# A change to a kernel

A Trainium2 kernel in raw Bass. Each change is traced through the code before it is run; then its result is given, and at the end why.

## The inputs

From the reference program:

~~~python
kernel_name = 'mk_xattn_seq_d1_seqx_r2_432b35'
~~~

The reference program's inputs, by name, type and shape:

~~~text
x: float32 [16, 256, 512]
ctx_1024: float32 [16, 256, 512]
fside_BxSx2_0: float32 [16, 256, 2]
fside_BxS2x2_0: float32 [16, 256, 2]
mask_BxS2_bf1: bool [16, 256]
L0_xattn_q_norm_g: float32 [512]
L0_xattn_q_norm_b: float32 [512]
L0_xattn_kv_norm_g: float32 [512]
L0_xattn_kv_norm_b: float32 [512]
L0_xattn_in_proj_w: float32 [1536, 512]
L0_xattn_in_proj_b: float32 [1536]
L0_xattn_out_proj_w: float32 [512, 512]
L0_xattn_out_proj_b: float32 [512]
L0_xattn_spatial_scale: float32 [16]
L0_xattn_spatial_offset: float32 [16]
L0_xattn_mlp_norm_g: float32 [512]
L0_xattn_mlp_norm_b: float32 [512]
L0_xattn_mlp_w1: float32 [2048, 512]
L0_xattn_mlp_b1: float32 [2048]
L0_xattn_mlp_w2: float32 [512, 2048]
L0_xattn_mlp_b2: float32 [512]
~~~

## The kernel

This version passes the check below. Parts that the changes do not touch are left out, as marked.

~~~python
import itertools
from contextlib import ExitStack
import concourse.bass as bass
from concourse import mybir
F32 = mybir.dt.float32
F16 = mybir.dt.float16
BF16 = mybir.dt.bfloat16
U8 = mybir.dt.uint8
ALU = mybir.AluOpType
ACT = mybir.ActivationFunctionType
AX = mybir.AxisListType
P = 128
# ... lines 13 to 23 left out
        self.engine, self.reached = engine, {}
    def wait_ge(self, sem, value):
        if value > self.reached.get(id(sem), 0):
            self.reached[id(sem)] = value
            self.engine.wait_ge(sem, value)
def due(slot, first, every, count):
    k, rest = divmod(slot - first, every)
    return (k,) if rest == 0 and 0 <= k < count else ()
def build_block(nc, x, ctx, tok_xy, q_xy, mask, w_qkv, w_o, w_1, w_2, cols, b_o, b_2, sp_scale, sp_offset, out, w2_dram):
# ... lines 33 to 40 left out
    MT = FF // P
# ... lines 42 to 47 left out
    with es:
# ... lines 49 to 61 left out
        CH, XT_RING, C_STAGES = 4, 3, 3
# ... lines 63 to 120 left out
        u = sb("u", [P, U_RING, CH, L], F32)
        hid = sb("hid", [P, HID_RING, CH, 2, L], F16)
# ... lines 123 to 145 left out
        def sems(name, count):
            return [sem(f"{name}{i}") for i in range(count)]
        DMA = 16
        G_Q, B_Q, G_KV, B_KV, B_IN, G_M, B_M, B_1 = 0, 4, 8, 12, 16, 28, 32, 36
        SEC_Q, SEC_K, SEC_V, SEC_O = range(4)
        ITEM, GROUP, BATCH = 1, HPG, H
        W1, W2 = range(2)
        N_CHUNKS = MT // CH
# ... lines 154 to 180 left out
        s_colsq, s_colsum, s_wsq, s_tot, s_mix, s_n2, s_pow, s_gs, s_cst = [
            sem(n) for n in ("s_colsq", "s_colsum", "s_wsq", "s_tot", "s_mix", "s_n2", "s_pow", "s_gs", "s_cst")]
# ... lines 183 to 187 left out
        AT = {SEC_K: 0, SEC_Q: 1, SEC_V: 2, SEC_O: 3}
        N_W, AT_W1, AT_W2 = 12, 4, 8
# ... lines 190 to 214 left out
        GRAM = -2
# ... lines 216 to 220 left out
        for slot in range(FIRST_SLOT, LAST_SLOT):
# ... lines 222 to 235 left out
        ps_bias = {SEC_K: ps_down[0], SEC_Q: ps_down[1], SEC_V: ps_pv}
# ... lines 237 to 246 left out
        def row_of(sec):
            return row_q if sec == SEC_Q else row_kv
# ... lines 249 to 281 left out
        def qk_bias(G, which):
            sec = SEC_Q if which else SEC_K
# ... lines 284 to 287 left out
        def c_half(n, half_of):
            if n < N_CHUNKS:
                rows = w_1[2 * half_of * P:(2 * half_of + 2) * P, n * D:(n + 1) * D]
            else:
                m = KT * (n - N_CHUNKS) + 2 * half_of
# ... lines 293 to 302 left out
        def sync_program(engine):
# ... lines 304 to 341 left out
            def h_turn(b, tt):
                gate.wait_ge(s_hlo, n_half(b, tt))
                gate.wait_ge(s_m1, MT * (b - 1))
                gate.wait_ge(s_wlo, n_piece(2 * N_CHUNKS - 3, KT - 1))
# ... lines 346 to 362 left out
            def load_weight(sec):
                e.dma_start(w_stage[sec][:], w_src(sec)).then_inc(s_w[sec - SEC_V], DMA)
            def load_quarters(sec):
                for k in range(KT):
                    e.dma_start(w_stage[sec][:, k, :], w_src(sec)[:, k, :]).then_inc((s_wk if sec == SEC_K else s_wq)[k], DMA)
            def load_chunk(n, half_of):
                if n >= C_STAGES:
                    gate.wait_ge(s_wlo, n_piece(n - C_STAGES, 2 * half_of + 1))
                    gate.wait_ge(s_brow, 3 + min(n - C_STAGES + 1, N_CHUNKS))
                dst = c_stage[n % C_STAGES][:, 2 * half_of:2 * half_of + 2, :]
                e.dma_start(dst, c_half(n, half_of)).then_inc(s_wc[n % C_STAGES][half_of], DMA)
            def store_w2(s):
                gate.wait_ge(s_wlo, n_piece(N_CHUNKS, s))
# ... lines 376 to 386 left out
            for slot in range(FIRST_SLOT, LAST_SLOT + 1):
                if slot == -32:
                    e.dma_start(cols_sb[:], cols).then_inc(s_cols, DMA)
                for sec, at_slot in ((SEC_K, -31), (SEC_Q, -29)):
                    if slot == at_slot:
                        load_quarters(sec)
                for sec, at_slot in ((SEC_V, -25), (SEC_O, -14)):
                    if slot == at_slot:
# ... lines 395 to 427 left out
                for step in due(slot, -6, 2 * ITEM, 2 * N_CHUNKS * 2):
# ... lines 429 to 432 left out
        def tensor_program(engine):
            e, gate = engine, Gate(engine)
            def weight_bias(sec):
                gate.wait_ge(s_cols, DMA)
                b_ln = B_Q if sec == SEC_Q else B_KV
                if sec == SEC_V:
                    gate.wait_ge(s_row, ROW_Q)
                for k in range(KT):
                    if sec == SEC_V:
                        gate.wait_ge(s_w[0], DMA)
                    else:
                        gate.wait_ge((s_wk if sec == SEC_K else s_wq)[k], DMA)
                    for q in range(KT):
                        mm = e.matmul(ps_bias[sec][32 * q:32 * q + 1, 0:P], cols_sb[:, b_ln + k:b_ln + k + 1], w_stage[sec][:, k, q * P:(q + 1) * P],
                                      start=(k == 0), stop=(k == KT - 1))
                mm.then_inc(s_brow)
            def turn_bias(sec):
                gate.wait_ge(s_row, AT[sec] + 1)
                gate.wait_ge(s_id, ID_EYE)
                e.transpose(bias_turned(ps_bias[sec], 1), row_of(sec)[0:ROWS, :], ident[0:ROWS, 0:ROWS]).then_inc(s_bturn)
            def turn_bias_1():
                gate.wait_ge(s_row, ROW_1)
                for c in range(N_CHUNKS):
                    mm = e.transpose(bias_turned(ps_bias_1, c), rows_1[0:ROWS, c * P:(c + 1) * P], ident[0:ROWS, 0:ROWS])
                mm.then_inc(s_bturn)
            def w1_bias(c, k):
                gate.wait_ge(s_wc[c % C_STAGES][k // 2], n_staged(c))
                for q in range(KT):
                    mm = e.matmul(ps_bias_1[32 * q:32 * q + 1, c * P:(c + 1) * P], cols_sb[:, B_M + k:B_M + k + 1], staged(c, k)[:, q * P:(q + 1) * P],
                                  start=(k == 0), stop=(k == KT - 1))
                if k == KT - 1:
                    mm.then_inc(s_brow)
            def value_bias_out():
                gate.wait_ge(s_bcol, BIAS_V)
                gate.wait_ge(s_w[1], DMA)
                for k in range(KT):
                    mm = e.matmul(ps_pv[:], bias_v[:, k, :], w_stage[SEC_O][:, k, :], start=(k == 0), stop=(k == KT - 1))
                mm.then_inc(s_brow_o)
            def column_totals():
                gate.wait_ge(s_colsum, 1)
                gate.wait_ge(s_id, ID_ONES)
                e.matmul(ps_tot[:, 0:13], one[:].to_broadcast([P, P]), sums[:, 0:13], start=True, stop=True).then_inc(s_tot)
            def total(w):
                gate.wait_ge(s_mix, 4)
                if w >= 2:
                    gate.wait_ge(s_top, 1)
                gate.wait_ge(s_n2, w)
                if AT_W1 <= w < AT_W2:
                    gate.wait_ge(s_top, 1)
                    factors = mix_top[:].to_broadcast([P, P])
                else:
                    factors = (mix[:, MIX[w]:MIX[w] + 1] if w in MIX else one[:]).to_broadcast([P, P])
                if w in (AT[SEC_V], AT[SEC_O]):
                    gate.wait_ge(s_wsq, WSQ[w])
                    squares = sums[:, of_tensor(w)]
                elif w < AT_W1:
                    gate.wait_ge(s_wsq, WSQ[w])
                    squares = w_ssq[:, w, :]
                else:
                    gate.wait_ge(s_wh, w - AT_W1 + 1)
                    squares = ssq[:, w - AT_W1:w - AT_W1 + 1]
                parts = squares.shape[-1]
                for k in range(parts):
                    mm = e.matmul(ps_tot[:, of_tensor(w)], factors, squares[:, k:k + 1], start=(k == 0), stop=(k == parts - 1))
                mm.then_inc(s_tot)
            def mix_spread():
                gate.wait_ge(s_mix, 4)
                gate.wait_ge(s_id, ID_EYE)
                gate.wait_ge(s_n2, 2)
                e.matmul(spread_of, mix[:, 2:3].to_broadcast([P, P]), ident[:], start=True, stop=True).then_inc(s_spread)
            def gram(n):
                for half_of in range(2):
                    gate.wait_ge(s_wc[n % C_STAGES][half_of], n_staged(n))
                gate.wait_ge(s_top, 1)
                gate.wait_ge(s_n2, AT_W1 - 1 + n)
                gate.wait_ge(s_wh, n)
                for k in range(KT):
                    rows = upper_halves(n, k)
                    for q in range(KT):
                        block = rows[:, q * P:(q + 1) * P]
                        mm = e.matmul(gram_of, block, block, start=(k == 0 and q == 0), stop=(k == KT - 1 and q == KT - 1))
                mm.then_inc(s_gram)
            def qk_project():
                for G in range(N_HG):
                    b, hg = divmod(G, HG)
                    for which, sec in ((0, SEC_K), (1, SEC_Q)):
                        for tt in range(LC):
                            gate.wait_ge(s_xt[2 * which + tt], DMA * (b + 1))
                        gate.wait_ge(s_qklo, n_qk(G, which) - 1)
                        gate.wait_ge(s_wlo, AT[sec] + 1)
                        for k in range(KT):
                            for wp, xp in PASSES:
                                last = (k, wp, xp) == (KT - 1,) + PASSES[-1]
                                mm = e.matmul(ps_qk[:, which * L:(which + 1) * L], w_sec[sec][:, wp, k, hg * P:(hg + 1) * P],
                                              xT_of(b, which)[:, :, xp * KT + k, :], start=(k, wp, xp) == (0, 0, 0), stop=last)
                                if last:
                                    mm.then_inc(s_qk)
                                yield
            def vo_project():
                for use in vo_uses:
                    kind, b, tt = use
                    if kind == "v":
                        gate.wait_ge(s_xt[tt], DMA * (b + 1))
                        gate.wait_ge(s_wlo, AT[SEC_V] + 1)
                    else:
                        gate.wait_ge(s_alo, 4 * b + 4)
                        gate.wait_ge(s_wlo, AT[SEC_O] + 1)
                    gate.wait_ge(*vo_empty(use))
                    for k in range(KT):
                        for xp, wp in PASSES:
                            first, last = (k, xp, wp) == (0, 0, 0), (k, xp, wp) == (KT - 1,) + PASSES[-1]
                            if kind == "v":
                                mm = e.matmul(ps_vo[:], xT_of(b, 0)[:, tt, xp * KT + k, :],
                                              w_sec[SEC_V][:, wp, k, :], start=first, stop=last)
                            else:
                                mm = e.matmul(ps_vo[:], attnT[:, b % 2, xp, k, tt * P:(tt + 1) * P],
                                              w_sec[SEC_O][:, wp, k, :], start=first, stop=last)
                            if last:
                                mm.then_inc(s_v if kind == "v" else s_o)
                            yield
            def scores(i):
                ring, j = (i // 4) % STACK_RING, i % 4
                query = query_side(i // 4)
                gate.wait_ge(s_stack[ring], n_stack(i // 4))
                gate.wait_ge(s_max, 2 * (i - 1) + 2)
                for lc in range(LC):
                    mm = e.matmul(ps_s[:, lc * T:(lc + 1) * T], stack[0:97, ring, j, query, lc * P:(lc + 1) * P],
                                  stack[0:97, ring, j, 1 - query, :], start=True, stop=True)
                mm.then_inc(s_score)
            def turn(i):
                ring = i % SOFT_RING
                gate.wait_ge(s_bcol, BIAS_Q)
                gate.wait_ge(s_pnorm, i + 1)
                gate.wait_ge(s_whole, i - 1)
                for tc in range(TC):
                    for lc in range(LC):
                        at_col = tc * L + lc * P
                        mm = e.transpose(ps_down[i % 2][:, at_col:at_col + P], soft[:, ring, lc, tc * P:(tc + 1) * P], ident[:])
                mm.then_inc(s_turn)
            def attend_whole(G):
                b, hg = divmod(G, HG)
                gate.wait_ge(s_whole, HPG * G + HPG)
                gate.wait_ge(s_vhi, n_half(b, 1))
                gate.wait_ge(s_bo_all, 1)
                gate.wait_ge(s_alo, G)
                for tc in range(TC):
                    for j in range(HPG):
                        h = hg * HPG + j
                        mm = e.matmul(ps_pv[32 * j:32 * j + 32, 0:L], v_whole[:, b, tc, h * HD:(h + 1) * HD],
                                      pT_whole[:, (4 * G + j) % PT_RING, tc, :], start=(tc == 0), stop=(tc == TC - 1))
                mm.then_inc(s_pv)
            def attend(G):
                b, hg = divmod(G, HG)
                for i in range(4 * G, 4 * G + HPG):
                    gate.wait_ge(s_pt[i % PT_RING], n_pt(i))
                gate.wait_ge(*v_ready(b, 1))
                gate.wait_ge(s_alo, G)
                rounds = [(tc, pp, vp) for tc in range(TC) for pp, vp in PASSES]
                for n, (tc, pp, vp) in enumerate(rounds):
                    for j in range(HPG):
                        h = hg * HPG + j
                        mm = e.matmul(ps_pv[32 * j:32 * j + 32, 0:L], v_parts[:, b % 2, tc, vp, h * HD:(h + 1) * HD],
                                      pT[:, (4 * G + j) % PT_RING, pp * LC * TC + tc:(pp + 1) * LC * TC:TC, :],
                                      start=(n == 0), stop=(n == len(rounds) - 1))
                mm.then_inc(s_pv)
            def mlp_up(s):
                b, m = divmod(s, MT)
                for tt in range(LC):
                    gate.wait_ge(s_ht[tt], DMA * (b + 1))
                gate.wait_ge(s_wlo, n_piece(N_CHUNKS - 1, KT - 1))
                gate.wait_ge(s_u, s - 1)
                gate.wait_ge(s_n2, N_W)
                gate.wait_ge(s_bcol, BIAS_1)
                for k in range(KT):
                    for wp, xp in PASSES:
                        mm = e.matmul(ps_up[s % 2][:, 0:L], w_1_sb[:, wp, k, m * P:(m + 1) * P], hT[:, b % 2, :, xp * KT + k, :],
                                      start=(k, wp, xp) == (0, 0, 0), stop=(k, wp, xp) == (KT - 1,) + PASSES[-1])
                mm.then_inc(s_m1)
            def mlp_down(s):
                b, m = divmod(s, MT)
                chunk, i = divmod(s, CH)
                gate.wait_ge(s_hidlo, chunk + 1)
                gate.wait_ge(s_w2[s % W2_RING], DMA * (s // W2_RING + 1))
                gate.wait_ge(s_whole, FIRST)
                gate.wait_ge(s_wh, 2 * N_CHUNKS)
                for tt in range(LC):
                    if m == 0:
                        gate.wait_ge(s_out, 2 * (b - 1) + tt + 1)
                    for hp, wp in PASSES:
                        mm = e.matmul(ps_down[tt][:], hid[:, chunk % HID_RING, i, hp, tt * P:(tt + 1) * P], w_2_sb[:, s % W2_RING, wp, :],
                                      start=(m == 0 and (hp, wp) == PASSES[0]), stop=(m == MT - 1 and (hp, wp) == PASSES[-1]))
                mm.then_inc(s_m2)
            def clear_rows():
                e.matmul(ps_bias_1[:], w_sec[SEC_K][:, HI, 0, 0:P], w_sec[SEC_K][:, HI, 0, :], start=True, stop=True)
            def warm(count, *banks):
                gate.wait_ge(s_id, ID_FILL)
                for n in range(count):
                    e.matmul(banks[n % len(banks)][:], fill[:, 0, 0:P], fill, start=True, stop=True)
            def keep_busy(bank, count):
                gate.wait_ge(s_wlo, AT[SEC_K] + 1)
                for _ in range(count):
                    e.matmul(bank[:], w_sec[SEC_K][:, HI, 0, 0:P], w_sec[SEC_K][:, HI, 0, :], start=True, stop=True)
            STEPS = KT * len(PASSES)
            SLOT_STEPS = 14
            VO_FILL = 6
            qk, vo, vo_ready = qk_project(), vo_project(), 0
            for slot in range(FIRST_SLOT, LAST_SLOT + 1):
# ... lines 640 to 646 stand in the diff
                    scores(slot + 1)
                for i in due(slot, 3, ITEM, FIRST):
                    turn(i)
                for sec, at_slot in ((SEC_K, -31), (SEC_Q, -29), (SEC_V, -3)):
                    if slot == at_slot:
                        weight_bias(sec)
                if slot == 0:
                    clear_rows()
                if slot == 4:
                    value_bias_out()
                for s in due(slot, UP, ITEM, N_STEPS):
                    mlp_up(s)
                for which in range(2):
                    for G in due(slot, QK_PROJ + 2 * which, GROUP, N_HG):
                        for _ in range(STEPS):
                            next(qk)
                for w in range(N_W):
                    if slot == TOTAL[w]:
# ... lines 665 to 678 stand in the diff
                    vo_ready += STEPS * len(due(slot, V_PROJ[tt], BATCH, B))
                    vo_ready += STEPS * len(due(slot, O_PROJ[tt], BATCH, B))
                vo_done = min(VO_FILL, vo_ready)
                for _ in range(vo_done):
                    next(vo)
                vo_ready -= vo_done
                for G in due(slot, 8, GROUP, FIRST_HG):
                    attend_whole(G)
                for G in due(slot, 9 + GROUP * FIRST_HG, GROUP, N_HG - FIRST_HG):
                    attend(FIRST_HG + G)
                for i in due(slot, UP, ITEM, N_ITEMS - 1 - UP):
                    scores(UP + 1 + i)
                if 0 <= slot < DOWN:
                    taken = 1 + (2 if due(slot, 3, ITEM, FIRST) else 0) + (5 if due(slot, 8, GROUP, FIRST_HG) else 0) + (6 if slot % 2 else 0) + (6 if slot >= UP else 0)
                    taken += vo_done + (1 if due(slot, 1, ITEM, MT) else 0) + (5 if due(slot, GRAM, CH, 2 * N_CHUNKS) else 0)
                    taken += 16 if slot == 4 else 0
                    gate.wait_ge(s_bcol, BIAS_Q)
                    gate.wait_ge(s_whole, min(slot - 3, FIRST))
                    keep_busy(ps_down[slot % 2], max(0, SLOT_STEPS - taken))
                for s in due(slot, DOWN, ITEM, N_STEPS):
                    mlp_down(s)
        def scalar_program(engine):
            e, gate = engine, Gate(engine)
            def columns_square():
                gate.wait_ge(s_cols, DMA)
                e.activation(cols_sq[:], cols_sb[:], ACT.Square).then_inc(s_colsq)
            def quarter_squares(sec):
                for k in range(KT):
                    gate.wait_ge((s_wk if sec == SEC_K else s_wq)[k], DMA)
                    gate.wait_ge(s_wsq, KT * AT[sec] - KT + k + 1)
                    e.activation(square_out[:, k * D:(k + 1) * D], w_stage[sec][:, k, :], ACT.Square,
                                 accum_out=w_ssq[:, AT[sec], k:k + 1]).then_inc(s_wsq)
            def weight_square(sec):
                w = AT[sec]
                gate.wait_ge(s_w[sec - SEC_V], DMA)
                gate.wait_ge(s_wsq, WSQ[w - 1])
                e.activation(square_out[:], w_stage[sec][:].rearrange("p k n -> p (k n)"), ACT.Square,
                             accum_out=sums[:, of_tensor(w)]).then_inc(s_wsq)
            def bias_row(sec):
                gate.wait_ge(s_brow, AT[sec] + 1)
                if sec == SEC_V:
                    gate.wait_ge(s_bturn, ROW_K)
                e.activation(row_of(sec)[0:ROWS, :], bias_rows(ps_bias[sec]), ACT.Copy).then_inc(s_row)
            def bias_rows_1():
                gate.wait_ge(s_brow, 3 + N_CHUNKS)
                gate.wait_ge(s_mkept, DMA)
                gate.wait_ge(s_colsum, 1)
                e.activation(rows_1[0:ROWS, :], ps_bias_1[0:ROWS, :], ACT.Copy).then_inc(s_row)
            def weight_hi(sec, pieces):
                gate.wait_ge(s_gs, GAINED_Q if sec == SEC_Q else GS[AT[sec]])
                for k in pieces:
                    scale = factor[:, 2:3] if sec == SEC_O else gain[:, sec, k:k + 1]
                    e.activation(w_sec[sec][:, HI, k, :], w_stage[sec][:, k, :], ACT.Copy, scale=scale).then_inc(s_whi)
            def w1_hi(c, k):
                gate.wait_ge(s_gs, GS[AT_W1 + c])
                gate.wait_ge(s_wlo, 2)
                gate.wait_ge(s_brow, 2)
                e.activation(w_1_sb[:, HI, k, c * D:(c + 1) * D], staged(c, k), ACT.Copy, scale=gain_1[:, c, k:k + 1]).then_inc(s_whi)
            def w2_hi(s):
                c, m = divmod(s, CH)
                gate.wait_ge(s_gs, GS[AT_W2 + c])
                gate.wait_ge(s_w2st[s % W2_RING], DMA * (s // W2_RING))
                e.activation(w_2_sb[:, s % W2_RING, HI, :], staged(N_CHUNKS + c, m), ACT.Copy, scale=w_2_scale[:, c:c + 1]).then_inc(s_whi)
            def v_hi(b, tt):
                gate.wait_ge(s_v, n_half(b, tt))
                if b < 2:
                    e.activation(v_whole[:, b, tt, :], ps_vo[:], ACT.Copy).then_inc(s_vhi)
                    return
                gate.wait_ge(s_pv, 4 * (b - 2) + 4)
# ... lines 748 to 756 left out
                e.activation(hi, twice, ACT.Identity, bias=qk_bias(G, which)).then_inc(s_qkhi)
            def exps(i):
                ring = i % SOFT_RING
                gate.wait_ge(s_one, (i - SOFT_RING) // 2 + 1)
                for lc in range(LC):
                    gate.wait_ge(s_max, 2 * i + lc + 1)
                    e.activation(soft[:, ring, lc, :], soft[:, ring, lc, :], ACT.Exp, scale=-1.0, bias=neg_max[:, ring, lc:lc + 1],
                                 accum_out=row_sum[:, ring, lc:lc + 1]).then_inc(s_exp)
            def scaled_sums(k):
                pair_of = slice(2 * k % SOFT_RING, 2 * k % SOFT_RING + 2)
                gate.wait_ge(s_exp, 4 * k + 4)
                gate.wait_ge(s_inv, k - SOFT_RING // 2 + 1)
                e.activation(row_one[:, pair_of, :], row_sum[:, pair_of, :], ACT.Copy, scale=1.0 / P_SCALE).then_inc(s_one)
            def whole(i):
                gate.wait_ge(s_turn, i + 1)
                gate.wait_ge(s_pv, (i - PT_RING) // 4 + 1)
                e.activation(pT_whole[:, i % PT_RING, :, :].rearrange("p c l -> p (c l)"), ps_down[i % 2][:], ACT.Copy).then_inc(s_whole)
            def attn_hi(G):
                b, hg = divmod(G, HG)
                gate.wait_ge(s_pv, G + 1)
                gate.wait_ge(s_o, n_half(b - 2, 1))
                e.activation(attnT[:, b % 2, HI, hg, :], ps_pv[:, 0:L], ACT.Copy, scale=1.0 / P_SCALE).then_inc(s_ahi)
            def dist_square(b, c):
                gate.wait_ge(s_xy, DMA * (b + 1))
                gate.wait_ge(s_cst, 1)
                gate.wait_ge(s_bias, H * (b - DIST_RING + 1))
                gate.wait_ge(s_d2, b)
                gate.wait_ge(s_hlo, 2 * (b - 2))
                for lc in range(LC):
                    dst = (dist[:, b % DIST_RING, lc, :], sq[:, lc, :])[c]
                    col = (b * LC + lc) * 2 + c
                    e.activation(dst, tok_rows[:, c, :], ACT.Square, bias=q_neg[:, col:col + 1]).then_inc(s_sq)
            def dist_sqrt(b):
                gate.wait_ge(s_d2, b + 1)
                d = dist[:, b % DIST_RING, :, :]
                e.activation(d, d, ACT.Sqrt).then_inc(s_dist)
            def up_out(s):
                chunk, i = divmod(s, CH)
                gate.wait_ge(s_m1, s + 1)
                gate.wait_ge(s_hidlo, chunk - U_RING + 1)
                gate.wait_ge(s_gs, GS[AT_W1 + 3])
                gate.wait_ge(s_bcol, BIAS_1)
                gate.wait_ge(s_wlo, n_piece(2 * N_CHUNKS - 2, KT - 1))
                e.activation(u[:, chunk % U_RING, i, :], ps_up[s % 2][:, 0:L], ACT.Identity, scale=up_scale[:, chunk % N_CHUNKS:chunk % N_CHUNKS + 1],
                             bias=bias_1[:, s % MT:s % MT + 1]).then_inc(s_u)
            def mlp_gelu(chunk):
                gate.wait_ge(s_u, CH * (chunk + 1))
                tile = u[:, chunk % U_RING, :, :]
                e.activation(tile, tile, ACT.Gelu).then_inc(s_gelu)
            for slot in range(FIRST_SLOT, LAST_SLOT + 1):
                if slot == -32:
                    columns_square()
                for k in due(slot, 2, 2, N_ITEMS // 2):
                    scaled_sums(k)
                for which in range(2):
                    for G in due(slot, QK_PROJ + 2 * which + 1, GROUP, N_HG):
                        qk_hi(G, which)
                for G in due(slot, 10, GROUP, N_HG):
                    if slot >= UP:
                        attn_hi(G)
                for i in due(slot, 4, ITEM, FIRST):
                    whole(i)
                for i in due(slot, 0, ITEM, N_ITEMS):
                    exps(i)
                for G in due(slot, 10, GROUP, N_HG):
                    if slot < UP:
                        attn_hi(G)
                for s in due(slot, UP, ITEM, N_STEPS):
                    up_out(s)
# ... lines 826 to 832 stand in the diff
                    bias_rows_1()
                for sec, at_slot in ((SEC_K, -25), (SEC_Q, -20), (SEC_V, -3)):
                    if slot == at_slot:
                        weight_hi(sec, range(KT))
                for half_of in due(slot, 1, ITEM, 2):
                    weight_hi(SEC_O, range(2 * half_of, 2 * half_of + 2))
                for sec, at_slot in ((SEC_K, -31), (SEC_Q, -30)):
                    if slot == at_slot:
                        quarter_squares(sec)
                if slot == -6:
                    dist_sqrt(0)
                for sec, at_slot in ((SEC_V, -6), (SEC_O, -4)):
                    if slot == at_slot:
                        weight_square(sec)
                for c in range(2):
                    if slot == -22:
                        dist_square(0, c)
                    for b in after_first(slot, -1 + c, 7 + c):
                        dist_square(b, c)
                for step in due(slot, 2, ITEM, MT):
                    w1_hi(*divmod(step, KT))
                for s in due(slot, 18, ITEM, MT):
                    w2_hi(s)
                for chunk in due(slot, UP + CH - 1, CH, B * N_CHUNKS):
                    mlp_gelu(chunk)
                for b in after_first(slot, 2, 10):
                    dist_sqrt(b)
        def vector_program(engine):
            e, gate = engine, Gate(engine)
            def column_sums():
                gate.wait_ge(s_colsq, 1)
                e.tensor_reduce(sums[:, 0:13], cols_sq[:].rearrange("p (s k) -> p s k", k=KT), AX.X, ALU.add).then_inc(s_colsum)
            def mix_columns():
                gate.wait_ge(s_tot, 1)
                for n, (g, shift) in enumerate(((2, 3), (0, 1), (7, 8))):
                    e.scalar_tensor_tensor(out=mix[:, n:n + 1], in0=ps_tot[:, shift:shift + 1], scalar=1.0 / D, in1=sums[:, g:g + 1],
                                           op0=ALU.mult, op1=ALU.add).then_inc(s_mix)
                e.tensor_scalar(bias_d[:], ps_tot[:, 4:13], 1.0 / D, None, ALU.mult).then_inc(s_mix)
            def mix_largest():
                gate.wait_ge(s_spread, 1)
                e.tensor_reduce(mix_top[:], spread_of, AX.X, ALU.max).then_inc(s_top)
            def diagonal(n):
                gate.wait_ge(s_gram, n + 1)
                gate.wait_ge(s_tot, AT_W1 + n + 1)
                gate.wait_ge(s_id, ID_EYE)
                gate.wait_ge(s_bturn, ROW_Q)
                gate.wait_ge(s_wh, n)
                e.scalar_tensor_tensor(out=diag_out[:], in0=gram_of, scalar=1.0, in1=ident[:], op0=ALU.mult, op1=ALU.mult,
                                       accum_out=ssq[:, n:n + 1]).then_inc(s_wh)
            def square_norm(w):
                gate.wait_ge(s_tot, w + 2)
                mine, square = norm2[:, w:w + 1], ps_tot[:, of_tensor(w)]
                if w in BIASED:
                    bias = {AT[s]: s for s in (SEC_K, SEC_Q, SEC_V)}.get(w, 5 + w - AT_W1)
                    gate.wait_ge(s_mix, 4)
                    e.tensor_scalar(mine, square, bias_d[:, bias:bias + 1], TINY, ALU.add, ALU.max).then_inc(s_n2)
                else:
                    e.tensor_scalar(mine, square, TINY, None, ALU.max).then_inc(s_n2)
            def gains(w):
                gate.wait_ge(s_pow, w + 1)
                mine, my_inv = norm[:, w:w + 1], inv[:, w:w + 1]
                e.reciprocal(my_inv, mine).then_inc(s_invw)
                gate.wait_ge(s_invw, w + 1)
                if w < AT[SEC_O]:
                    sec = {AT[s]: s for s in (SEC_K, SEC_Q, SEC_V)}[w]
                    g = G_Q if sec == SEC_Q else G_KV
                    e.tensor_scalar(gain[:, sec, :], cols_sb[:, g:g + KT], my_inv, W_SCALE, ALU.mult, ALU.mult).then_inc(s_gs)
                    if sec != SEC_V:
                        e.tensor_scalar(b_scale[:, sec:sec + 1], my_inv, A_SCALE, None, ALU.mult).then_inc(s_gs)
                elif w == AT[SEC_O]:
                    e.tensor_scalar(factor[:, 2:3], my_inv, W_SCALE_WIDE, None, ALU.mult).then_inc(s_gs)
                    e.scalar_tensor_tensor(out=factor[:, 3:4], in0=mine, scalar=1.0 / (A_SCALE * W_SCALE_WIDE),
                                           in1=norm[:, AT[SEC_V]:AT[SEC_V] + 1], op0=ALU.mult, op1=ALU.mult).then_inc(s_gs)
                elif w < AT_W2:
                    c = w - AT_W1
                    e.tensor_scalar(gain_1[:, c, :], cols_sb[:, G_M:G_M + KT], my_inv, W_SCALE_WIDE, ALU.mult, ALU.mult).then_inc(s_gs)
                    if c == N_CHUNKS - 1:
                        e.tensor_scalar(up_scale[:], norm[:, AT_W1:AT_W2], 1.0 / (H_SCALE * W_SCALE_WIDE), None, ALU.mult).then_inc(s_gs)
# ... lines 911 to 913 left out
            def score_factors():
                key, query = slice(AT[SEC_K], AT[SEC_K] + 1), slice(AT[SEC_Q], AT[SEC_Q] + 1)
# ... lines 916 to 919 left out
            def hidden_norm():
                e.tensor_tensor(hid_norm[:, 0, :], norm[:, AT_W2:N_W], norm[:, AT_W1:AT_W2], ALU.mult).then_inc(s_n2)
                gate.wait_ge(s_n2, N_W + 1)
                e.tensor_tensor(hid_norm[:, 1, :], hid_norm[:, 0, :], hid_norm[:, 0, :], ALU.mult).then_inc(s_n2)
                gate.wait_ge(s_n2, N_W + 2)
                e.tensor_reduce(norm2[:, N_W:N_W + 1], hid_norm[:, 1, :], AX.X, ALU.add).then_inc(s_n2)
                gate.wait_ge(s_n2, N_W + 3)
                e.tensor_scalar(norm2[:, N_W:N_W + 1], norm2[:, N_W:N_W + 1], TINY, None, ALU.max).then_inc(s_n2)
# ... lines 928 to 936 left out
            def small_scale():
                gate.wait_ge(s_gs, GS[AT[SEC_Q]])
                e.tensor_scalar(scale_neg[:], scale_neg[:], factor[:, 1:2], -1.0, ALU.mult, ALU.mult).then_inc(s_cst)
                e.tensor_scalar(offset_sb[:], offset_sb[:], factor[:, 1:2], None, ALU.mult).then_inc(s_cst)
            def bias_column(sec):
# ... lines 942 to 945 left out
                gate.wait_ge(s_gs, GAINED_Q if sec == SEC_Q else GS[AT[sec]])
                e.tensor_scalar(bias_qkv[:, part], bias_qkv[:, part], b_scale[:, sec:sec + 1], None, ALU.mult).then_inc(s_bcol)
            def bias_v_spread():
                gate.wait_ge(s_bturn, ROW_V)
                gate.wait_ge(s_wsq, WSQ[3])
                part = slice(SEC_V * KT, (SEC_V + 1) * KT)
                e.tensor_tensor(bias_qkv[:, part], bias_columns(ps_bias[SEC_V], 1), cols_sb[:, B_IN + SEC_V * KT:B_IN + (SEC_V + 1) * KT],
# ... lines 953 to 971 left out
            def w1_lo(c, k):
                gate.wait_ge(s_whi, n_hi(AT_W1 + c, k))
# ... lines 974 to 978 left out
            def w2_lo(s):
                c, m = divmod(s, CH)
                gate.wait_ge(s_whi, n_hi(AT_W2, s))
                e.scalar_tensor_tensor(out=w_2_sb[:, s % W2_RING, LO, :], in0=staged(N_CHUNKS + c, m), scalar=w_2_scale[:, c:c + 1],
# ... lines 983 to 1014 left out
                e.scalar_tensor_tensor(out=lo, in0=src, scalar=qk_bias(G, which), in1=hi[:, 0, :], op0=ALU.add, op1=ALU.subtract).then_inc(s_qklo)
            def score_max(i):
                ring = i % SOFT_RING
                gate.wait_ge(s_score, i + 1)
                gate.wait_ge(s_bias, i + 1)
                gate.wait_ge(s_exp, 2 * (i - SOFT_RING) + 2)
                gate.wait_ge(s_gs, GS[AT[SEC_Q]])
                for lc in range(LC):
                    e.tensor_tensor_reduce(soft[:, ring, lc, :], ps_s[:, lc * T:(lc + 1) * T], soft[:, ring, lc, :], factor[:, 0:1],
                                           3.0e38, ALU.add, ALU.min, neg_max[:, ring, lc:lc + 1]).then_inc(s_max)
            def inverse(k):
                pair_of = slice(2 * k % SOFT_RING, 2 * k % SOFT_RING + 2)
                gate.wait_ge(s_one, k + 1)
                gate.wait_ge(s_pnorm, min(2 * k - SOFT_RING + 2, FIRST))
                gate.wait_ge(s_plo, n_split(2 * k - SOFT_RING + 1))
                e.reciprocal(row_inv[:, pair_of, :], row_one[:, pair_of, :]).then_inc(s_inv)
            def p_lo(i):
                nat, ring = i % NAT_RING, i % SOFT_RING
                gate.wait_ge(s_phi, n_split(i))
                for lc in range(LC):
                    mine = e.scalar_tensor_tensor(out=p_nat[:, nat, LO, lc, :], in0=soft[:, ring, lc, :], scalar=row_inv[:, ring, lc:lc + 1],
                                                  in1=p_nat[:, nat, HI, lc, :], op0=ALU.mult, op1=ALU.subtract)
                mine.then_inc(s_plo)
            def attn_lo(G):
                b, hg = divmod(G, HG)
                gate.wait_ge(s_ahi, G + 1)
                e.scalar_tensor_tensor(out=attnT[:, b % 2, LO, hg, :], in0=ps_pv[:, 0:L], scalar=1.0 / P_SCALE, in1=attnT[:, b % 2, HI, hg, :],
                                       op0=ALU.mult, op1=ALU.subtract).then_inc(s_alo)
            def add_residual(b, tt):
                t = 2 * b + tt
                tile = x1[:, t % X1_RING, :]
                gate.wait_ge(s_o, t + 1)
                gate.wait_ge(s_xbo, t + 1)
                gate.wait_ge(s_gs, GS[AT[SEC_O]])
                e.scalar_tensor_tensor(out=tile, in0=ps_vo[:], scalar=factor[:, 3:4], in1=tile, op0=ALU.mult, op1=ALU.add).then_inc(s_x1)
            def h_stats(b, tt):
                t = 2 * b + tt
                gate.wait_ge(s_x1, t + 1)
                gate.wait_ge(s_hag, t - 1)
                e.bn_stats(stats[:, 4 + tt, :], x1[:, t % X1_RING, :]).then_inc(s_hst)
                gate.wait_ge(s_hst, t + 1)
                gate.wait_ge(s_hap, t - 1)
                e.bn_aggr(mean_var[:, 4 + tt, :], stats[:, 4 + tt, :]).then_inc(s_hag)
                gate.wait_ge(s_hag, t + 1)
                gate.wait_ge(s_hrs, t - 1)
                e.tensor_scalar(shift[:, 4 + tt:5 + tt], mean_var[:, 4 + tt, 0:1], -1.0, None, ALU.mult)
                e.tensor_scalar(var_eps[:, 4 + tt:5 + tt], mean_var[:, 4 + tt, 1:2], LN_EPS, H_SCALE ** -2, ALU.add, ALU.mult).then_inc(s_hve)
            def hid_lo(chunk):
                gate.wait_ge(s_hidhi, chunk + 1)
                e.scalar_tensor_tensor(out=hid[:, chunk % HID_RING, :, LO, :], in0=u[:, chunk % U_RING, :, :], scalar=hid_scale[:, chunk % N_CHUNKS:chunk % N_CHUNKS + 1],
                                       in1=hid[:, chunk % HID_RING, :, HI, :], op0=ALU.mult, op1=ALU.subtract).then_inc(s_hidlo)
            def mlp_out(t):
                tile = x1[:, t % X1_RING, :]
                gate.wait_ge(s_m2, MT * (t // 2 + 1))
                gate.wait_ge(s_xb2, t + 1)
                e.scalar_tensor_tensor(out=tile, in0=ps_down[t % 2][:], scalar=factor[:, 4:5], in1=tile, op0=ALU.mult, op1=ALU.add).then_inc(s_out)
            for slot in range(FIRST_SLOT, LAST_SLOT + 1):
                if slot == -31:
                    column_sums()
                for i in due(slot, 0, ITEM, N_ITEMS):
                    score_max(i)
                for k in due(slot, 2, 2, N_ITEMS // 2):
                    inverse(k)
                for b, n in at_tile(slot, (-30, -29, -17, -17), (-30, -30, -28, -28), (1, 2, 4, 4), (9, 10, 15, 15)):
                    norm_stats(b, n)
                    norm_aggregate(b, n)
                for b, which in at_pair(slot, (-29, -17), (-30, -28), (2, 4), (10, 15)):
                    norm_eps(b, which)
                if slot == -30:
# ... lines 1084 to 1091 stand in the diff
                    if slot == GAIN[w]:
                        gains(w)
                if slot == 31:
                    hidden_norm()
                if slot == 33:
                    hidden_scales()
                if slot == -26:
                    small_negate()
                if slot == -21:
                    bias_column(SEC_K)
                if slot == -5:
                    bias_column(SEC_Q)
                    masks()
                    score_factors()
                if slot == 3:
                    bias_v_spread()
                if slot == 5:
                    bias_out()
                if slot == 21:
                    bias1_columns()
                for tt in range(LC):
                    for b in due(slot, O_PROJ[tt] + 2, BATCH, B):
                        add_residual(b, tt)
                        h_stats(b, tt)
                    for b in due(slot, DOWN + MT, BATCH, B):
                        mlp_out(2 * b + tt)
                for i in due(slot, 3 + FIRST, ITEM, SPLIT):
                    p_lo(FIRST + i)
                for which in range(2):
                    for G in due(slot, QK_PROJ + 2 * which + 1, GROUP, N_HG):
                        qk_lo(G, which)
                if slot == -4:
                    small_scale()
                for G in due(slot, 10, GROUP, N_HG):
                    if slot >= UP:
                        attn_lo(G)
                for chunk in due(slot, UP + CH + 1, CH, B * N_CHUNKS):
                    hid_lo(chunk)
                for sec, pieces, at_slot in ((SEC_K, range(1), -26), (SEC_K, range(1, KT), -25), (SEC_Q, range(KT), -20),
                                            (SEC_V, range(KT), -3)):
                    if slot == at_slot:
                        weight_lo(sec, pieces)
                for half_of in due(slot, 1, ITEM, 2):
                    weight_lo(SEC_O, range(2 * half_of, 2 * half_of + 2))
                for b, n in at_tile(slot, (-19, -18, -10, -9), (-30, -28, -25, -24), (4, 5, 7, 8), (13, 14, 22, 23)):
                    x_lo(b, n)
                for tt in range(LC):
                    for b in due(slot, H_APPLY[tt] + 1, BATCH, B):
                        h_lo(b, tt)
                for step in due(slot, 3, ITEM, MT):
                    w1_lo(*divmod(step, KT))
                for s in due(slot, 19, ITEM, MT):
                    w2_lo(s)
                for G in due(slot, 10, GROUP, N_HG):
                    if slot < UP:
                        attn_lo(G)
                for tt in range(LC):
                    for b in due(slot, V_PROJ[tt] + 2, BATCH, B):
                        if b >= 2:
                            v_lo(b, tt)
        def gpsimd_program(engine):
            e, gate = engine, Gate(engine)
            def norm_root(w):
                gate.wait_ge(s_n2, w + 1 if w < N_W else N_W + 4)
                gate.wait_ge(s_id, ID_HALF)
                e.tensor_tensor(norm[:, w:w + 1], norm2[:, w:w + 1], half[:, 0, 0:1], ALU.pow).then_inc(s_pow)
            def norm_rstd(b, which):
                gate.wait_ge(s_ve, n_pair(b, which))
# ... lines 1160 to 1183 left out
            def h_hi(b, tt):
                gate.wait_ge(s_hap, n_half(b, tt))
                gate.wait_ge(s_ht[tt], DMA * b)
                if tt == 1:
                    gate.wait_ge(s_wh, 2 * N_CHUNKS)
# ... lines 1189 to 1215 left out
            def hid_hi(chunk):
                gate.wait_ge(s_gelu, chunk + 1)
                gate.wait_ge(s_m2, CH * (chunk - HID_RING + 1))
                gate.wait_ge(s_gs, GS_ALL)
                gate.wait_ge(s_wlo, n_piece(2 * N_CHUNKS - 1, KT - 1))
                e.tensor_scalar(hid[:, chunk % HID_RING, :, HI, :], u[:, chunk % U_RING, :, :], hid_scale[:, chunk % N_CHUNKS:chunk % N_CHUNKS + 1], 1.0,
# ... lines 1222 to 1244 left out
            for slot in range(FIRST_SLOT, LAST_SLOT + 1):
                for w in range(AT_W1):
# ... lines 1247 to 1266 left out
                for w in range(AT_W1, N_W):
# ... lines 1268 to 1273 left out
                for chunk in due(slot, UP + CH, CH, B * N_CHUNKS):
# ... lines 1275 to 1324 left out
~~~

## The check

Each version is built for the chip and then run in the instruction-level simulator with its race detector on. The run must end, and the outputs must be finite and agree with the reference within bounds. A version can fail by a data race, a semaphore race, a deadlock, NaN or inf, wrong values, a read of memory that it has not written, or a refusal by the build. The simulator fills memory that was never written with NaN and refuses most reads of bytes that still belong to an earlier tile.

## Change 1, to the kernel above

~~~diff
--- before.py
+++ after.py
@@ -640,7 +640,7 @@
                 if slot == -32:
                     warm(10, ps_down[0], ps_down[1])
                     column_totals()
-                for at_slot, count in ((-30, 1), (-28, 1), (-8, 12), (-6, 6)):
+                for at_slot, count in ((-30, 1), (-28, 1), (-8, 8), (-6, 6)):
                     if slot == at_slot:
                         warm(count, ps_pv)
                 if -1 <= slot < UP:
@@ -665,14 +665,18 @@
                         total(w)
                 if slot == -9:
                     mix_spread()
+                if slot == -8:
                     turn_bias(SEC_K)
+                if slot == -6:
                     turn_bias(SEC_Q)
                 if slot == 1:
                     turn_bias(SEC_V)
                 if slot == 18:
                     turn_bias_1()
-                for n in due(slot, GRAM, CH, 2 * N_CHUNKS):
-                    gram(n)
+                if slot == GRAM + 1:
+                    gram(0)
+                for n in due(slot, GRAM + CH, CH, 2 * N_CHUNKS - 1):
+                    gram(n + 1)
                 for step in due(slot, 1, ITEM, MT):
                     w1_bias(*divmod(step, CH))
                 for tt in range(2):
@@ -826,7 +830,7 @@
                 for tt in range(TC):
                     for b in due(slot, V_PROJ[tt] + 2, BATCH, B):
                         v_hi(b, tt)
-                for sec, at_slot in ((SEC_K, -26), (SEC_Q, -24), (SEC_V, 0)):
+                for sec, at_slot in ((SEC_K, -24), (SEC_Q, -24), (SEC_V, 0)):
                     if slot == at_slot:
                         bias_row(sec)
                 if slot == 17:
@@ -1084,8 +1088,10 @@
                     mix_columns()
                 if slot == -8:
                     mix_largest()
-                for n in due(slot, GRAM + 1, CH, 2 * N_CHUNKS):
-                    diagonal(n)
+                if slot == GRAM + 2:
+                    diagonal(0)
+                for n in due(slot, GRAM + 1 + CH, CH, 2 * N_CHUNKS - 1):
+                    diagonal(n + 1)
                 for w in range(N_W):
                     if slot == NORM[w]:
                         square_norm(w)
~~~

### Trace

1. The hunks, in order.
   - Tensor queue: `warm` at slot -8 drops from 12 to 8 matmuls into `ps_pv`.
   - Tensor queue: `turn_bias(SEC_K)` goes from slot -9 to -8 and `turn_bias(SEC_Q)` from -9 to -6. They touch banks `ps_down[0]` and `ps_down[1]`, `row_kv`, `row_q` and `s_bturn`.
   - Tensor queue: `gram(0)` goes from slot -2 to -1. It touches `gram_of` and `s_gram`.
   - Scalar queue: `bias_row(SEC_K)` goes from -26 to -24. It reads `ps_down[0]`, writes `row_kv` and increments `s_row`.
   - Vector queue: `diagonal(0)` goes from -1 to 0. It touches `diag_out`, `ssq[:, 0:1]` and `s_wh`.

2. Warm count. `warm` carries no increment, so no semaphore total changes. Each matmul is `start=True, stop=True` into `ps_pv`. The later use, `weight_bias(SEC_V)` at -3, begins with `start=(k == 0)` on the same queue, and matmuls start and complete in program order. Fewer fillers leave no bytes unwritten that anyone reads.

3. `bias_row(SEC_K)` at -24. The tuple order is K, Q, so `s_row` still counts K=1, Q=2, V=3, and `turn_bias` waits for `AT[sec] + 1` = 1, 2, 3. Does the scalar queue now block on something that needs `s_row` first? It now runs `weight_hi(SEC_K)` at -25 beforehand, which waits `s_gs`. That comes from `gains(0)`, `norm_root(0)`, `square_norm(0)` and `total(0)`. The printed waits of `total(0)` are `s_mix`, `s_n2` 0 and `s_wsq`, none of them `s_row`. The vector's partial `weight_lo` at -26 waits on `weight_hi`, not on the row.

4. `ps_down[0]` lives two slots longer. Its writers are `warm` at -32, `weight_bias(SEC_K)` at -31, then `turn_bias(SEC_K)`, which holds `gate.wait_ge(s_row, 1)`. The fillers at -30 and -28 use `ps_pv`, and `weight_bias(SEC_Q)` uses `ps_down[1]`. The read stays between its producer (`s_brow` >= 1) and its overwriter.

5. Turn of K at -8. `bias_column(SEC_K)` stands at vector slot -21; its wait lines are left out, but it presumably needs the K turn. Could the tensor queue, before that turn, wait on vector work after -21? That would be a ring. The candidate is `total(2)`, which waits `s_top` from vector slot -8; the first K projection waits `s_xt`, whose `x_lo` stands at vector -30 and -28.

6. `QK_PROJ` is not printed, but two lines bound it. The fill count adds `(6 if slot % 2 else 0)`: 12 half-width projection matmuls equal 6 full ones, so projections fall on odd slots. `qk_lo` of Q runs at `QK_PROJ + 3` and needs the Q bias column made at vector -5, so `QK_PROJ` >= -8. Together these give -7 or later. The K projection then comes after the K turn at -8. `total(2)` needs `weight_square(SEC_V)`, at scalar slot -6, so a slot before -8 is unlikely for it. The ring does not form on these numbers.

7. Turn of Q at -6. Its consumer `bias_column(SEC_Q)` is at vector -5. The tensor work at -8 to -6 needs `x_lo` (-30 and -28) and K's `weight_lo` (-26 and -25); all precede vector -5. `diagonal` waits `s_bturn` ROW_Q at slot 0, later still. The order K, Q, V on `s_bturn` is kept: -8, -6, 1. The V `bias_row` at slot 0 waits ROW_K before it overwrites `row_kv`.

8. Gram indices. `due(slot, GRAM + CH, CH, 2 * N_CHUNKS - 1)` starts at slot 2 with n=0 and calls `gram(1)`. The next is slot 6 with `gram(2)`, and the last of the seven (`N_CHUNKS` = 4) is slot 26 with `gram(7)`. These equal the old slots. `diagonal(1)` is at 3 and `diagonal(7)` at 27, also unchanged. The numbering of `s_gram` and `s_wh` stays 1 to 8.

9. Could `gram(0)` at -1 block? It waits `s_wc`, `s_top` 1, `s_n2` 3 and `s_wh` 0. `s_n2` 3 comes from `square_norm(2)`, ahead of V's `weight_lo` at -3. `total(4)` waits `s_wh` 1 from `diagonal(0)`. It would deadlock only if it stood at slot -1, where totals precede the gram; `TOTAL` is left out. With w1 work at scalar slot 2, slot 0 or later is natural. `diagonal(0)` now stands behind `score_max(0)` at vector 0, which needs `scores(0)`, issued at tensor -1 ahead of the gram. The loop closes.

10. PSUM bank of `gram_of`. The gram's `s_n2` wait and the diagonal's `s_tot` wait suggest that it shares a bank with `ps_tot`. The Trainium skill's PSUM page states that a TensorE write and a VectorE read in one bank and quadrant collide even at different addresses. `gram(0)` waits `s_n2` >= 3, covering the reads of `square_norm(0..2)` but not `square_norm(3)`. If `total(3)` were at slot -1, it would now precede `gram(0)`, and `square_norm(3)` could read the bank while the gram writes. If it is at slot 0 or later, `gram(0)` still comes first, and the diagonal waits `s_tot` 5 before reading. The bank assignment and `TOTAL[3]` are left out, so this stays a possible race and not a shown one.

11. Later overwrite of the gram bank. `total(4)` waits `s_wh` 1 and `gram(1)` waits `s_wh` 1, so the later `diagonal(0)` is still ordered before both. `ssq[:, 0:1]` is written before `total(4)` reads it through the same wait.

12. Weighing. No fault follows from the printed lines. The riskiest new access is the write of `gram(0)` at slot -1 beside the norm reads of the total bank, closed for the first three by `gate.wait_ge(s_n2, AT_W1 - 1 + n)`. A bank race with `square_norm(3)` is the leading alternative, and a queue deadlock comes next. The forecast is a pass with modest confidence.

Verdict before the run: it passes the check (chance of passing: 56 in 100).

### Result

The version failed with a data race.

~~~text
PsumBankConflict: PSUM bank conflict (core 0): PE WRITE(ps_up0) and the earlier DVE READ(ps_up0) both use PSUM bank 4, partitions 0-31, and nothing orders them: the earlier instruction is DVE instruction #60 and engine PE is only synchronized with DVE instructions through #59.
Prior Instruction I-5327 : DVE TensorScalarPtr wait:S[s_tot]>=5 out=[dt.float32@norm2_68_set+3:[[13, 128], [1, 1]]] in=[dt.float32@ps_up0_set+16:[[512, 128], [1, 1]], 0.00000000000000000001] op0=AluOpType.max reverse0=False op1=AluOpType.bypass reverse1=False apply_transpose=False is_tensor_scalar_addr=False is_scalar_tensor_tensor=False is_tensor_tensor_scan=False negate_second_output=False  update:S[s_n2]++1
Current Instruction I-11964 :  PE Matmult wait:S[s_wc0_1]>=16 out=[dt.float32@ps_up0_set+128:[[512, 128], [1, 128]]] in=[dt.bfloat16@c_stage0_116_set+1:[[4096, 128], [2, 128]], dt.bfloat16@c_stage0_116_set+1:[[4096, 128], [2, 128]]] start_tensor_calc=True stop_tensor_calc=False tile_size=(128, 128) tile_position=(0, 0) 
~~~

## Trying a fix

Step 10 found this. The DVE read is `square_norm(3)` (norm2+3, `s_tot`>=5); the PE write at ps_up0+128, bank 4, is `gram(0)`, covered only through DVE #59. `gram(0)` must await `s_n2` 4; later grams already await at least that.

~~~diff
--- before.py
+++ after.py
@@ -505,5 +505,5 @@
                     gate.wait_ge(s_wc[n % C_STAGES][half_of], n_staged(n))
                 gate.wait_ge(s_top, 1)
-                gate.wait_ge(s_n2, AT_W1 - 1 + n)
+                gate.wait_ge(s_n2, max(AT_W1, AT_W1 - 1 + n))
                 gate.wait_ge(s_wh, n)
                 for k in range(KT):
~~~

Count 4 on `s_n2` includes the read by `square_norm(3)`. The message shows that read before the first write of `gram(0)`, so it cannot stand behind `diagonal(0)` in the vector queue, and the wait forms no ring. For n >= 1 the count is unchanged, which avoids the risk of waiting for a total issued later. What remains is a hidden second fault in the moved `diagonal(0)`, whose buffer placement is left out; it seems unlikely. Chance of passing: 88 in 100.

The patched version passed the check.

The pass confirms that the race is gone and that no ring forms; the patched version was not run on a chip. The patch cures the fault, giving up only the overlap of `gram(0)` with `square_norm(3)`. The forecast's "a total issued later" guesses at the left-out `TOTAL`. No hunk was tested alone.

## Why change 1 failed

The rule comes from the message and from the Trainium skill's page on PSUM: a collision goes by bank and quadrant, so disjoint columns do not help. Before the change `gram(0)` ran at slot -2, and `diagonal(0)`, at vector slot -1 ahead of `square_norm(3)`, waited `s_gram` and so put the norm read after it. A chip is exposed wherever the two overlap; that timing was not run.

The trace in hindsight. Step 10 found the exact pair and wait value, then shelved it: "this stays a possible race and not a shown one". It kept open "If it is at slot 0 or later", which the printed code excludes.

In the passing kernel `diagonal(0)` stood at vector slot -1 and waited `s_tot` 5. `score_max(0)` follows it on that queue. `scores(1)`, at tensor slot 0, waits `s_max` 2 from `score_max(0)` and is issued before that slot's totals. A `total(3)` at slot 0 or later would therefore have hung the passing kernel. It must stand at -1 or earlier, so the moved `gram(0)` follows it for certain. `scores(0)` gives no cover, since its `s_max` value is 0.

The bank of `gram_of` is left out, though the `s_n2` and `s_tot` waits point to sharing. Step 12 therefore ranked a nearly forced race below a pass. The queue deadlock it placed next did not occur in the patched version.

To carry over. When a matmul, or the access that waits for it, changes places with another group in its PSUM bank, recount the waits of each against every ScalarE or VectorE access to the other's output, because queue order may have been the only protection. Use the passing kernel's freedom from deadlock to bound slots that are not printed.
